# A change to a kernel

A Trainium2 kernel in Tile. Each change is traced through the code before it is run; then its result is given, and at the end why.

## The inputs

The reference program's inputs, by name, type and shape:

~~~text
x: float32 [8, 256, 1024]
itok_B_0_23: int32 [8]
itok_B_2_6: int32 [8]
itok_B_4_50: int32 [8]
itok_B_3_7: int32 [8]
L0_cond_W: float32 [1024, 1024]
L0_cond_b: float32 [1024]
L0_cond_lora_As: float32 [32, 1024, 16]
L0_cond_lora_Bs: float32 [32, 16, 1024]
L1_cond_W_gate: float32 [2752, 1024]
L1_cond_W_up: float32 [2752, 1024]
L1_cond_W_down: float32 [1024, 2752]
L1_cond_A_gate: float32 [1, 16, 16, 1024]
L1_cond_B_gate: float32 [1, 16, 2752, 16]
L1_cond_A_up: float32 [1, 16, 16, 1024]
L1_cond_B_up: float32 [1, 16, 2752, 16]
L1_cond_A_down: float32 [1, 16, 16, 2752]
L1_cond_B_down: float32 [1, 16, 1024, 16]
L2_cond_A: float32 [64, 1024, 16]
L2_cond_B: float32 [64, 16, 1024]
L3_cond_A: float32 [8, 1024, 16]
L3_cond_B: float32 [8, 16, 1024]
~~~

## The kernel

This version passes the check below. Parts that the changes do not touch are left out, as marked.

~~~python
from collections import defaultdict, deque
from contextlib import ExitStack
import concourse.bass as bass
import concourse.tile as tile
from concourse import mybir
from concourse._compat import with_exitstack
F32 = mybir.dt.float32
I32 = mybir.dt.int32
AF = mybir.ActivationFunctionType
ALU = mybir.AluOpType
P = 128
D = 1024
NC = D // P
HC = NC // 2
NB = 8
S = 256
R = 16
SLOTS1 = 16
SLOTS2 = 64
TB = 1024
BB = TB // S
NBLK = NB * S // TB
NN = TB // 512
F = 2752
FC = 21
# ... lines 26 to 34 stand in the diff
NBIG = 22
@with_exitstack
def kernel_body(
    ctx: ExitStack,
    tc: tile.TileContext,
    xT: bass.AP,
    tok0: bass.AP,
    tok1: bass.AP,
    tok2: bass.AP,
    tok3: bass.AP,
    w0: bass.AP,
    b0: bass.AP,
    a0: bass.AP,
# ... lines 48 to 53 stand in the diff
    au: bass.AP,
    ad: list,
    bgu: list,
    bd: bass.AP,
    a23: bass.AP,
    a2s: bass.AP,
    bb2: bass.AP,
    bb3: bass.AP,
    outT: bass.AP,
):
# ... lines 64 to 71 left out
    dram = ctx.enter_context(tc.tile_pool(name="dram", bufs=1, space=bass.MemoryType.DRAM))
    ps_a = ctx.enter_context(tc.tile_pool(name="ps_a", bufs=2, space=bass.MemoryType.PSUM))
    ps_b = ctx.enter_context(tc.tile_pool(name="ps_b", bufs=1, space=bass.MemoryType.PSUM))
    ps_c = ctx.enter_context(tc.tile_pool(name="ps_c", bufs=1, space=bass.MemoryType.PSUM))
    ps_l = ctx.enter_context(tc.tile_pool(name="ps_l", bufs=4, space=bass.MemoryType.PSUM))
    def big(name):
        return upool.tile([P, BIG], F32, tag="u", name=name)
    def bank(pool, name):
        return pool.tile([P, 512], F32, tag=pool.name, name=name)
    ids = const.tile([P, 4, NB], I32, tag="ids", name="ids")
    for j, tok in enumerate((tok0, tok1, tok2, tok3)):
# ... lines 83 to 103 left out
    nc.vector.tensor_scalar(off_a, ids, float(P), part_f, op0=ALU.mult, op1=ALU.add)
    pairs = ids.rearrange("p l (k q) -> p l k q", q=2)
# ... lines 106 to 153 left out
    def gather_a(table, layer, blk, name, pool=apool, tag="a", width=NC * R):
# ... lines 155 to 166 left out
        nc.vector.scalar_tensor_tensor(t, ps, scale, mask, op0=ALU.mult, op1=ALU.mult)
# ... lines 168 to 173 left out
    def shrink(a, src, scale, name):
        ps = bank(ps_l, name)
# ... lines 176 to 180 left out
    def expand(ps, b, i, t, lo, hi, start=False):
# ... lines 182 to 189 left out
    def copy(dst, src, scale=1.0):
        nc.scalar.activation(dst, src, AF.Identity, scale=scale)
    units = []
    pending = []
    beside = deque()
    class Unit:
        def __init__(self, name, emit, share):
            self.name, self.emit, self.share = name, emit, share
            self.ahead = []
            units.append(self)
        def before(self, k, slot, f):
            self.ahead.append((k, slot, f))
        def at(self, slot, f):
            self.ahead.append((0, slot, f))
    def flush():
        while pending:
            pending.pop(0)()
    def weight_sums(engine, a11, a12, a21, a22, s):
        w = a11.shape[-1]
        s2, s3, s4 = (s[:, j * w : (j + 1) * w] for j in range(3))
        engine.tensor_sub(s3, a11, a21)
        engine.tensor_add(a21, a21, a22)
        engine.tensor_sub(s2, a21, a11)
        engine.tensor_sub(s4, a12, s2)
        return {1: a11, 2: a12, 3: s4, 4: a22, 5: a21, 6: s2, 7: s3}
    def token_sums(b11, b12, b21, b22, t1, t2, t3, t4):
        nc.vector.tensor_sub(t3, b22, b12)
        nc.vector.tensor_sub(t1, b12, b11)
# ... lines 218 to 233 stand in the diff
            self.raw, self.sums, self.tok, self.c = {}, {}, {}, {}
            self.units = []
            for s in range(len(ORDER)):
                u = Unit(f"{name}_{s}", lambda at, s=s: self.step(s, at), share[ORDER[s]])
                u.before(2 if nq == 1 else 1, 0, lambda s=s: self.load_tok(s))
                u.before(1, 1, lambda s=s: self.inner_sums(s))
                self.units.append(u)
            first = self.units[0]
            first.before(3, 0, lambda: (self.load("B11"), self.load("B12")))
            first.before(2, 0, lambda: self.load("B22"))
            first.before(1, 0, lambda: self.load("B21"))
            self.units[0].at(2, lambda: self.outer("T3", "B22", "B12", "sub"))
            self.units[1].at(3, lambda: self.outer("B12", "B12", "B11", "sub"))
            self.units[2].at(2, lambda: self.outer("B11", "T3", "B11", "add"))
            self.units[4].at(2, lambda: self.outer("B21", "B21", "B11", "sub"))
        ENDS = {2: (0, 0, "E"), 6: (0, 1, "Z"), 7: (1, 1, "Y"), 4: (1, 0, "X")}
        KEY = {1: "B11", 2: "B21", 3: "B22", 5: "B12", 6: "B11", 7: "T3", 4: "B21"}
        def load(self, key):
            t = big(f"w_{self.name}_{key}")[:, : self.nq * 1024]
            self.raw[key] = t
            self.load_raw(key, t)
        def load_tok(self, s):
            i = ORDER[s]
            self.tok[i] = []
            for kk in range(2):
                t = big(f"tk_{self.name}_{s}_{kk}")[:, : 7 * S]
                nc.sync.dma_start(out=t, in_=toks[self.blk][PLACE[i], kk])
                self.tok[i].append(t)
        def weights(self, i):
            return self.raw[self.KEY[i]].rearrange("p (q s m) -> p q s m", q=self.nq, s=4)
        def outer(self, out, a, b, op):
            if out not in self.raw:
                self.raw[out] = big(f"w_{self.name}_{out}")[:, : self.nq * 1024]
            f = nc.gpsimd.tensor_sub if op == "sub" else nc.gpsimd.tensor_add
            for q in range(self.nq):
                c = slice(q * 1024, (q + 1) * 1024)
                f(self.raw[out][:, c], self.raw[a][:, c], self.raw[b][:, c])
        def inner_sums(self, s):
            i = ORDER[s]
            w = self.weights(i)
            t = big(f"sw_{self.name}_{s}")[:, : self.nq * 1024]
            t = t.rearrange("p (s q m) -> p s q m", s=4, q=self.nq)
            m11, m12, m21, m22 = (w[:, :, j, :] for j in range(4))
            s1, s2, s3, s4 = (t[:, j] for j in range(4))
            nc.gpsimd.tensor_add(s1, m21, m22)
            nc.gpsimd.tensor_sub(s2, s1, m11)
            nc.gpsimd.tensor_sub(s3, m11, m21)
            nc.gpsimd.tensor_sub(s4, m12, s2)
            self.sums[i] = {1: m11, 2: m12, 3: s4, 4: m22, 5: s1, 6: s2, 7: s3}
# ... lines 283 to 304 stand in the diff
                1: ("X", None),
                2: ("E", "X"),
                3: ("Z", None),
                5: ("Y", None),
                6: ("X", "X"),
                7: ("X", "X"),
                4: ("X", "X"),
            }[i]
            if to not in self.c:
                self.result(to)
            out = self.c[to]
            old = self.c[base] if base else None
            def view(c, r, k):
                return c[:, :, r, 1 - k, :]
            def first(r, k, ps):
                if old is None:
                    copy(view(out, r, k), ps)
                else:
                    nc.vector.tensor_add(view(out, r, k), view(old, r, k), ps)
            def more(r, k, ps):
                nc.vector.tensor_add(view(out, r, k), view(out, r, k), ps)
                whole(r, k)
# ... lines 327 to 332 left out
            pa = half(ps_a, "pa")
# ... lines 334 to 336 left out
            pc = half(ps_c, "pc")
# ... lines 338 to 348 left out
            pb = half(ps_b, "pb")
# ... lines 350 to 355 left out
            def last():
                block(pa, 4)
                first(1, 0, pa)
                whole(1, 0)
                if i in self.ENDS:
# ... lines 361 to 366 stand in the diff
    def prepare_tokens(blk, kk, h):
        def add(cost, f):
            beside.append((cost, f))
        t = {}
        def outer():
            for n in ("sa", "sb"):
                t[n] = big(f"{n}_{blk}_{kk}").rearrange("p (i c t) -> p i c t", i=2, c=2)
        flat = [x.rearrange("p i c t -> p i (c t)") for x in h]
        def v(n, i):
            return t[n][:, i].rearrange("p c t -> p (c t)")
        add(0, outer)
        add(1.22, lambda: nc.vector.tensor_add(v("sa", 0), flat[1][:, 0], flat[1][:, 1]))
        add(1.22, lambda: nc.vector.tensor_sub(v("sa", 1), v("sa", 0), flat[0][:, 0]))
        add(1.22, lambda: nc.vector.tensor_sub(v("sb", 0), flat[0][:, 0], flat[1][:, 0]))
        add(1.22, lambda: nc.vector.tensor_sub(v("sb", 1), flat[0][:, 1], v("sa", 1)))
        def inner(n, get, place, count):
            def start():
                b = get().rearrange("p i c (j t) -> p i (c j) t", j=2)
                t[n, "b"] = b
                t[n, "t"] = big(f"tt_{n}_{blk}_{kk}")[:, : count * 1024].rearrange(
                    "p (i s t) -> p i s t", i=count, s=4
# ... lines 388 to 398 left out
            cost = 0.42 if count == 1 else 0.69
            sub, plus = nc.vector.tensor_sub, nc.vector.tensor_add
            b12, b11, b22, b21 = (b_(j) for j in range(4))
            t1, t2, t3, t4 = (t_(j) for j in range(4))
            add(0, start)
            add(cost, lambda: op(sub, 2, b22, b12))
            add(cost, lambda: op(sub, 0, b12, b11))
            add(cost, lambda: op(plus, 1, t3, b11))
            add(cost, lambda: op(sub, 3, b21, t2))
            def store():
                nc.sync.dma_start(
                    out=toks[blk][place : place + count, kk, :, 3 * S :].rearrange("i p t -> p i t"),
                    in_=t[n, "t"].rearrange("p i s t -> p i (s t)"),
                )
            add(0, store)
        inner("h0", lambda: h[0], 0, 2)
        inner("sa", lambda: t["sa"], 2, 2)
        inner("sb", lambda: t["sb"], 4, 2)
        inner("h1", lambda: h[1][:, 1:2], 6, 1)
# ... lines 418 to 426 stand in the diff
        st = sts[blk]
        def load_x():
            st["x"] = xs = [[None] * NN for _ in range(NC)]
            t = {}
            for n in range(NN):
                for h in range(2):
                    t[n, h] = big(f"x_{blk}_{n}_{h}").rearrange("p (c t) -> p c t", c=HC)
                for i, k in enumerate(arrival):
                    xs[k][n] = t[n, k // HC][:, k % HC, :]
# ... lines 436 to 441 left out
        def sum_x(c):
            xs = st["x"]
            t = big(f"xt_{blk}_{c}").rearrange("p (j t) -> p j t", j=4)
            b = xs[c] + xs[c + HC]
            token_sums(*b, *(t[:, j] for j in range(4)))
            st.setdefault("xm", {})[c] = {
                1: b[0], 2: b[2], 3: b[3], 4: t[:, 3], 5: t[:, 0], 6: t[:, 1], 7: t[:, 2]
            }
        def x1(k, n):
            key = "x1", n, k % 2
            if key not in st:
                st[key] = big(f"x1_{blk}_{n}_{k % 2}").rearrange(
                    "p (i c t) -> p i c t", i=2, c=2
                )
            return st[key][:, k // HC, (k // 2) % 2, :]
        def load_w(o):
            t = big(f"w0_{blk}_{o}").rearrange("p (j k) -> p j k", j=2)
            for j in range(2):
                nc.sync.dma_start(out=t[:, j], in_=w0[o + j * HC].rearrange("p c m -> p (c m)"))
            st["w", o] = t
# ... lines 462 to 468 stand in the diff
            nc.vector.scalar_tensor_tensor(
                x1(k, n), ps, bias[:, k : k + 1], st["x"][k][n], op0=ALU.add, op1=ALU.add
            )
        def more(k, n, ps):
            nc.vector.tensor_add(x1(k, n), x1(k, n), ps)
        def finished(kk):
            for n in range(NN):
                nc.sync.dma_start(
                    out=x1d[blk][n, kk], in_=st["x1", n, kk].rearrange("p i c t -> p (i c t)")
                )
            if blk == 0:
                prepare_tokens(blk, kk, [st["x1", n, kk] for n in range(NN)])
        def plain(o, at):
            p, x = o + HC, st["x"]
            pss = {}
            at(0)
            for n in range(NN):
                for j in (o, p):
                    pss[j, n] = bank((ps_a, ps_l)[n], f"pp_{blk}_{j}_{n}")
                for i, c in enumerate(arrival):
# ... lines 489 to 507 left out
        def job(o, at):
            p = o + HC
            w, moving = st["ws", o], [st["xm"][c] for c in range(HC)]
            n = f"0_{blk}_{o}"
            at(0)
            flush()
            pa, pc = bank(ps_a, f"pa_{n}"), bank(ps_c, f"pc_{n}")
            product(pa, w, moving, 1, True)
            with_bias(o, 0, pa)
            at(1)
            product(pc, w, moving, 5, True)
            with_bias(p, 1, pc)
            at(2)
            product(pa, w, moving, 6)
            with_bias(o, 1, pa)
            at(3)
            product(pc, w, moving, 3)
            at(4)
            product(pa, w, moving, 7)
            more(p, 1, pa)
            at(5)
            pb = bank(ps_b, f"pb_{n}")
            product(pb, w, moving, 2, True)
            at(6)
            product(pa, w, moving, 4)
            pl = bank(ps_l, f"pl_{n}")
            b, t = st["b0"], st["t0"]
            expand(pb, b, o, t, 0, 64)
            expand(pc, b, o, t, 64, 128)
            expand(pa, b, p, t, 0, 64)
            expand(pl, b, p, t, 64, 128, start=True)
            more(o, 0, pb)
            more(o, 1, pc)
            with_bias(p, 0, pa)
            more(p, 1, pl)
            at(7)
        for i, o in enumerate((0, 2, 1, 3)):
            if blk == 0 and i == 0:
                u = Unit("0_plain", lambda at, o=o: plain(o, at), 0)
                u.before(1, 0, lambda o=o: load_w(o))
                u.before(1, 0, load_x)
                for c in range(HC):
                    u.before(1, 0, lambda c=c: sum_x(c))
            else:
                u = Unit(f"0_{blk}_{o}", lambda at, o=o: job(o, at), 1.3)
                u.before(1, 0, lambda o=o: load_w(o))
                u.before(1, 3, lambda o=o: sum_w(o))
                if i == 0:
                    u.before(1, 0, load_x)
                    for c in range(HC):
                        u.before(1, 4 + c // 2, lambda c=c: sum_x(c))
# ... lines 559 to 564 stand in the diff
            const.tile([P, 512], F32, tag=f"td{n}", name=f"td_{blk}_{n}") for n in range(NN)
        ]
        def tables(g):
            b = bgpool.tile([P, 2, NN, P], F32, tag="bg", name=f"bgu_{blk}_{g}")
            for table in range(2):
                for n in range(NN):
# ... lines 571 to 577 left out
        def shrink_hidden(g, n, h):
            a, chunks = st["ad", g]
            ps = bank(ps_l, f"pd_{blk}_{g}_{n}")
            for r in range(len(h)):
                shrink_into(ps, r, a, chunks, r, n, h[r], True, True)
            rows, td = slice(0, 32 * len(h)), st["td"][n]
            if g == REST:
                nc.vector.memset(td, 0.0)
            nc.vector.tensor_add(td[rows], td[rows], ps[rows])
        def expand_gu(table, n, g, r, ps, cols=slice(0, P), outs=slice(0, P)):
# ... lines 588 to 596 left out
        def job(g):
            held = {}
            def raw(key, t):
                nc.sync.dma_start(out=t, in_=wgu[g][int(key[1]) - 1, int(key[2]) - 1])
            def done(n, table, c):
                c = c.rearrange("p q i j t -> p (q i) (j t)")
                lo = {}
                def lora():
                    for r in range(4):
                        lo[r] = bank(ps_l, f"pl_{blk}_{g}_{n}_{table}_{r}")
                        expand_gu(table, n, g, r, lo[r])
                last = (n, 1 - table) in held
                other = held.get((n, 1 - table))
                held[n, table] = c
                def each(f, *get):
                    for r in range(4):
                        beside.append((0.69, lambda r=r: f(*(x(r) for x in get))))
                def at(t):
                    return lambda r: t[:, r]
                def bank_of(r):
                    return lo[r]
                add_, mul = nc.vector.tensor_add, nc.vector.tensor_mul
                beside.append((0, lora))
                if table == 1:
                    each(add_, bank_of if last else at(c), at(c), bank_of)
                else:
                    for r in range(4):
                        beside.append((0.69, lambda r=r: add_(c[:, r], c[:, r], lo[r])))
                        beside.append(
                            (0, lambda r=r: nc.scalar.activation(lo[r], c[:, r], AF.Sigmoid))
                        )
                    each(mul, bank_of if last else at(c), at(c), bank_of)
# ... lines 629 to 642 stand in the diff
            held = {}
            def raw(key, t):
                kh, table = int(key[1]) - 1, int(key[2]) - 1
                if table == 0:
                    nc.sync.dma_start(out=t, in_=wrem[kh, 0])
                    return
                nc.sync.dma_start(out=t[:, :512], in_=wrem[kh, 1, :, :512])
                w = t[:, 512:].rearrange("p (c m) -> p c m", m=P)
                for j in range(2):
                    a = st["agu"][j].rearrange("p b (r c) -> p c (b r)", c=NC)
                    nc.scalar.copy(
                        w[:, :, j * BB * R : (j + 1) * BB * R], a[:, kh * HC : (kh + 1) * HC, :]
                    )
            def done(n, table, c):
                c = c.rearrange("p q i j t -> p (q i) (j t)")
                held[n, table] = c
                if (n, 1 - table) not in held:
                    return
                g, u = held[n, 0], held[n, 1]
# ... lines 662 to 666 left out
                def spread(j):
                    src = slice(64 * j + 32 * n, 64 * j + 32 * n + 32)
                    ps = bank(ps_l, f"pt_{blk}_{n}_{j}")
# ... lines 670 to 674 left out
                def lora():
# ... lines 676 to 679 left out
                    for j in range(2):
                        half = slice(FR * j, FR * j + FR)
# ... lines 682 to 686 left out
                left = slice(0, FR)
# ... lines 688 to 690 left out
                def multiply(to, x, y):
                    beside.append((0.69, lambda: nc.vector.tensor_mul(to(), x(), y())))
                beside.append((0, lora))
                beside.append((0.69, lambda: nc.vector.tensor_add(g[:, 0], g[:, 0], lo[0])))
                beside.append((0.69, lambda: nc.vector.tensor_add(u[:, 0], u[:, 0], lo[1])))
                beside.append((0.69, lambda: nc.vector.tensor_add(g[:, 1], g[:, 1], lo[2])))
                beside.append((0, gates))
                for a, b, c in ((g[:, 0], 0, slice(0, P)), (g[left, 1], 2, left)):
                    multiply(lambda b=b, c=c: lo[b][c], lambda a=a: a, lambda b=b, c=c: lo[b][c])
                multiply(lambda: hr[:, 0, n], lambda: u[:, 0], lambda: lo[0])
                multiply(lambda: hr[left, 1, n], lambda: u[left, 1], lambda: lo[2][left])
                beside.append((1.2, hidden))
            q = Quads(blk, f"1_{blk}_r", 1, raw, done, SHARE_REST)
            def shrink_tables():
                st["agu"] = [
                    gather_a(t, 1, blk, f"agu_{blk}_{j}") for j, t in enumerate((ag, au))
                ]
            q.units[0].ahead.insert(0, (3, 0, shrink_tables))
            q.units[0].before(2, 0, lambda: tables(REST))
        rest()
        for g in range(REST):
# ... lines 712 to 734 stand in the diff
                t = big(f"ht_{blk}_{g}").rearrange("p (j t) -> p j t", j=4)
# ... lines 736 to 744 stand in the diff
                for j in range(2)
# ... lines 746 to 752 stand in the diff
                }
                for k in range(2)
            ]
        def rank_rows():
            for n in range(NN):
                rows = slice(64 + 32 * n, 96 + 32 * n)
                t = big(f"rr_{blk}_{n}").rearrange("p (r t) -> p r t", r=4)[rows]
                for r in range(4):
                    copy(t[:, r], st["td"][n][32 * r : 32 * r + 32], 0.5)
                nc.vector.tensor_add(t[:, 0:2], t[:, 0:2], t[:, 2:4])
                nc.vector.tensor_add(t[:, 0], t[:, 0], t[:, 1])
                nc.vector.tensor_mul(st["hr"][rows, 1, n], t[:, 0], mask[rows])
        def load_w(o, g):
            t = big(f"wd_{blk}_{g}_{o}")
# ... lines 767 to 773 stand in the diff
                gather(wr, bd, off_d[:, blk : blk + 1])
                nc.sync.dma_start(out=wr[:FR], in_=wrest)
# ... lines 776 to 791 stand in the diff
            pa, pc = bank(ps_a, f"pa_{n}"), bank(ps_c, f"pc_{n}")
            product(pa, w, moving, 1, True)
            more(o, 0, pa)
            at(1)
            product(pc, w, moving, 5, True)
            more(p, 1, pc)
            at(2)
            flush()
            at(3)
            product(pa, w, moving, 6)
            more(o, 1, pa)
            at(4)
            product(pc, w, moving, 3)
            more(o, 1, pc)
            at(5)
            pb = bank(ps_b, f"pb_{n}")
            product(pb, w, moving, 2, True)
            more(o, 0, pb)
            at(6)
            product(pa, w, moving, 7)
            more(p, 1, pa)
            at(7)
            def last():
                product(pa, w, moving, 4)
                more(p, 0, pa)
            pending.append(last)
        def tables23():
# ... lines 819 to 823 left out
            ps = bank(ps_l, f"pba_{blk}")
            for c in range(NC):
                for n in range(NN):
                    both = slice(2 * n * R, 2 * (n + 1) * R)
# ... lines 828 to 842 left out
        def shrink23(chunks):
            if chunks[0] == 0:
                st["p23"] = bank(ps_l, f"p23_{blk}")
            for c in chunks:
                for r in range(4):
                    shrink_into(
                        st["p23"],
                        r,
                        (st["b2"], st["b3"])[r % 2],
                        NC,
                        c,
                        r // 2,
                        st["x2"][c][r // 2],
                        c == 0,
                        c == NC - 1,
                    )
        def last_layers():
            flush()
            x2 = st["x2"]
            shrink23([HC - 1, NC - 1])
            ps = st["p23"]
            t = rank_out(ps, 1.0, f"t2_{blk}")
            nc.tensor.matmul(ps, st["ba"], t, start=False, stop=True, skip_group_check=True)
            t = rank_out(ps, 1.0, f"t23_{blk}")
            for o in range(NC):
                pss = [bank(ps_l, f"p23_{blk}_{o}_{n}") for n in range(NN)]
                for n in range(NN):
                    expand(pss[n], st["a23"], o, t, 64 * n, 64 * n + 64, start=True)
                for n in range(NN):
                    nc.vector.tensor_add(x2[o][n], x2[o][n], pss[n])
                    at = blk * TB + n * 512
                    nc.scalar.dma_start(
                        out=outT[o * P : (o + 1) * P, at : at + 512], in_=x2[o][n]
                    )
        def next_tokens(kk):
            h = []
            for n in range(NN):
                t = big(f"xn_{blk}_{n}_{kk}")
# ... lines 881 to 904 stand in the diff
    for blk in range(NBLK):
        gate_up(blk)
        down_projection(blk)
    hooks = defaultdict(list)
    for i, u in enumerate(units):
        for k, slot, f in u.ahead:
            hooks[(i - k, slot) if i >= k else (-1, 0)].append(f)
    for f in hooks[-1, 0]:
        f()
    for i, u in enumerate(units):
        def at(slot):
            for f in hooks.pop((i, slot), ()):
                f()
            spent = 0
            while beside and spent < u.share:
                cost, f = beside.popleft()
                f()
                spent += cost
# ... lines 923 to 939 left out
def kernel(**inputs):
# ... lines 941 to 949 left out
    down = g["L1_cond_W_down"].T
    a_down = g["L1_cond_A_down"][0].transpose(0, 2, 1)
    def expand_gu(f0, f1):
        t = np.stack([x[:, :, f0:f1] for x in (bg, bu)])
        t = np.pad(t, ((0, 0), (0, 0), (0, 0), (0, 4 * P - (f1 - f0))))
        return np.ascontiguousarray(t.reshape(-1, P))
    def quads(tables, q):
        w = np.stack(tables).reshape(2, 2, 2, 2, P, q, 2, P)
        w = w.transpose(1, 0, 4, 5, 6, 2, 3, 7)
        return np.ascontiguousarray(w.reshape(2, 2, P, -1))
    def shrink_down(lo, hi):
        a = a_down[:, lo:hi]
        return _shrink(np, np.pad(a, ((0, 0), (0, -(hi - lo) % P), (0, 0))))
    def pairs(f0, f1):
        w = _weight(np, down[f0 * P : f1 * P])
        w = np.stack([w[:HC], w[HC:]], 1)
        w = w.transpose(0, 2, 1, 3, 4)
# ... lines 967 to 972 stand in the diff
        "xT": np.ascontiguousarray(g["x"].reshape(NB * S, D).T),
        "tok0": g["itok_B_0_23"],
        "tok1": g["itok_B_2_6"],
        "tok2": g["itok_B_4_50"],
        "tok3": g["itok_B_3_7"],
        "w0": _weight(np, g["L0_cond_W"].T),
        "b0": np.ascontiguousarray(g["L0_cond_b"].reshape(NC, P).T),
        "a0": _shrink(np, g["L0_cond_lora_As"]),
        "bb0": expands(g["L0_cond_lora_Bs"]),
        "wgu": [
# ... lines 983 to 989 stand in the diff
        "ad": [shrink_down(lo, hi) for lo, hi in _groups()],
        "bgu": [expand_gu(lo, hi) for lo, hi in _groups()],
        "bd": expands(g["L1_cond_B_down"][0].transpose(0, 2, 1)),
        "a23": np.concatenate([expands(g[f"L{i}_cond_A"].transpose(0, 2, 1)) for i in (2, 3)]),
        "a2s": _shrink(np, g["L2_cond_A"]),
        "bb2": _shrink(np, g["L2_cond_B"].transpose(0, 2, 1)),
        "bb3": _shrink(np, g["L3_cond_B"].transpose(0, 2, 1)),
# ... lines 997 to 999 left out
    def declare(name, a):
        sent[name] = np.ascontiguousarray(a)
        return nc.dram_tensor(
            name, a.shape, mybir.dt.from_np(a.dtype), kind="ExternalInput"
        ).ap()
    for name, a in arrays.items():
        if isinstance(a, list):
            args[name] = [declare(f"in_{name}_{i}_dram", part) for i, part in enumerate(a)]
# ... lines 1008 to 1015 left out
~~~

## The check

Each version is built for the chip and then run in the instruction-level simulator with its race detector on. The run must end, and the outputs must be finite and agree with the reference within bounds. A version can fail by a data race, a semaphore race, a deadlock, NaN or inf, wrong values, a read of memory that it has not written, or a refusal by the build. The simulator fills memory that was never written with NaN and refuses most reads of bytes that still belong to an earlier tile. Tile gives a tile its slot at its first write; tiles of one tag take their slots in the order in which the code first writes them, while other ready work may be reordered; a deadlock over slots is found when the kernel is built. The race detector takes semaphore waits and drains, with what follows from them, as order. Queue order serves between TensorE's matmuls and transposes, except in the row-tile case below; on another engine it does not order a compute instruction's write after an earlier compute instruction's read, whatever the distance. It also counts as data races, when nothing orders them, two engines on one PSUM bank and 32-partition quadrant, reads included; two matmuls from different row tiles of one tiling mode into one bank and quadrant; and two Pool instructions in which different Q7 cores both read or both write the same 16 partitions, the cores being counted from each operand's start partition. A wait on an engine's compute instruction covers its earlier compute instructions. Most reads of SBUF or PSUM bytes last written under another tensor's name are refused, padding included.

## Change 1, to the kernel above

~~~diff
--- before.py
+++ after.py
@@ -26,9 +26,12 @@
 FR = F - FC * P
 GROUPS = ((0, 4), (4, 8), (8, 12), (12, 16), (16, 20), (20, 21))
 REST = len(GROUPS) - 1
+KQ = 4
 PLACE = {1: 0, 2: 1, 5: 2, 6: 3, 7: 4, 3: 5, 4: 6}
 SLOT = {1: 0, 3: 1, 2: 2, 5: 3, 6: 4, 7: 5, 4: 6}
 ORDER = (1, 2, 3, 5, 6, 7, 4)
+HPLACE = {1: 0, 2: 1, 3: 2, 5: 3, 6: 4, 7: 5, 4: 6}
+WPLACE = {5: 0, 6: 1, 7: 2, 3: 3}
 SHARE = {1: 1.1, 2: 0.8, 3: 1.1, 5: 0.7, 6: 0.3, 7: 0.3, 4: 0.8}
 SHARE_REST = {1: 0.5, 2: 0.3, 3: 0.5, 5: 0.3, 6: 0.2, 7: 0.2, 4: 0.3}
 BIG = 2048
@@ -48,6 +51,7 @@
     bb0: bass.AP,
     wgu: list,
     wrem: bass.AP,
+    wd2: bass.AP,
     wd: list,
     wrest: bass.AP,
     ag: bass.AP,
@@ -218,16 +222,17 @@
         nc.vector.tensor_add(t2, t3, b11)
         nc.vector.tensor_sub(t4, b21, t2)
     def product(ps, w, moving, j, start=False):
-        for k, m in enumerate(moving):
+        for k, (v, m) in enumerate(zip(w, moving)):
             nc.tensor.matmul(
                 ps,
-                w[j][:, k * P : (k + 1) * P],
+                v[j],
                 m[j],
                 start=start and k == 0,
                 stop=k == len(moving) - 1,
                 skip_group_check=True,
             )
     class Quads:
+        deep = 2
         def __init__(self, blk, name, nq, load_raw, done, share):
             self.blk, self.name, self.nq = blk, name, nq
             self.load_raw, self.done = load_raw, done
@@ -283,22 +288,28 @@
         def result(self, key):
             t = big(f"c_{self.name}_{key}")[:, : self.nq * 1024]
             self.c[key] = t.rearrange("p (q i j t) -> p q i j t", q=self.nq, i=2, j=2)
+        def operands(self, i):
+            w, tok = self.sums.pop(i), self.tok.pop(i)
+            return (
+                lambda j, q, kk: w[j][:, q, kk * P : (kk + 1) * P],
+                lambda j, kk: tok[kk][:, SLOT[j] * S : (SLOT[j] + 1) * S],
+            )
         def step(self, s, at):
             i, nq = ORDER[s], self.nq
             n = f"{self.name}_{s}"
-            w, tok = self.sums.pop(i), self.tok.pop(i)
+            w, tok = self.operands(i)
             def half(pool, name):
                 t = pool.tile([P, 512], F32, tag=pool.name, name=f"{name}_{n}")
                 return t[:, : nq * S].rearrange("p (q t) -> p q t", q=nq)
             def block(ps, j, start=False):
                 for q in range(nq):
-                    for kk in range(2):
+                    for kk in range(self.deep):
                         nc.tensor.matmul(
                             ps[:, q, :],
-                            w[j][:, q, kk * P : (kk + 1) * P],
-                            tok[kk][:, SLOT[j] * S : (SLOT[j] + 1) * S],
+                            w(j, q, kk),
+                            tok(j, kk),
                             start=start and q == 0 and kk == 0,
-                            stop=kk == 1,
+                            stop=kk == self.deep - 1,
                             skip_group_check=True,
                         )
             to, base = {
@@ -361,6 +372,92 @@
                     n, table, key = self.ENDS[i]
                     self.done(n, table, self.c.pop(key))
             pending.append(last)
+    class Down(Quads):
+        deep = KQ
+        LIE = {1: (0, 0), 5: (0, 1), 6: (1, 0), 3: (1, 1), 2: (2, 0), 7: (2, 1)}
+        def __init__(self, blk, name, done):
+            self.blk, self.name, self.nq, self.done = blk, name, 2, done
+            self.c, self.w, self.h, self.both, self.ps, self.left = {}, {}, {}, {}, {}, {}
+            self.units = []
+            for s in range(len(ORDER)):
+                u = Unit(f"{name}_{s}", lambda at, s=s: self.step(s, at), 0.7)
+                u.before(2, 5, lambda s=s: self.load_first(s))
+                u.before(1, 0, lambda s=s: self.load_second(s))
+                u.before(1, 1, lambda s=s: self.sum_weights(s))
+                u.before(1, 2, lambda s=s: self.sum_later(s))
+                u.at(0, lambda s=s: self.sum_now(s))
+                self.units.append(u)
+        def source(self, i, k):
+            c = slice(k * 1024, (k + 1) * 1024)
+            if i in WPLACE:
+                return wsum[WPLACE[i], :, c]
+            return wd2[{1: 0, 2: 1, 4: 3}[i], :, c]
+        def tiles(self, kind, s, count):
+            return [
+                big(f"{kind}{j}_{self.name}_{s}").rearrange("p (a c) -> p a c", a=2)
+                for j in range(count)
+            ]
+        def load_first(self, s):
+            i = ORDER[s]
+            w, h = self.tiles("dw", s, 2), self.tiles("dh", s, 2)
+            self.w[s], self.h[s] = w, h
+            tok = hk[self.blk][HPLACE[i]]
+            nc.sync.dma_start(out=w[0][:, 0], in_=self.source(i, 0))
+            nc.sync.dma_start(out=w[0][:, 1], in_=self.source(i, 2))
+            nc.sync.dma_start(out=h[0], in_=tok[:, 0:2])
+            nc.sync.dma_start(out=h[1][:, 1], in_=tok[:, 3])
+        def load_second(self, s):
+            i = ORDER[s]
+            self.w[s] += self.tiles("dx", s, 1)
+            self.h[s] += self.tiles("dk", s, 1)
+            both = self.both[s] = self.tiles("db", s, 1)[0]
+            nc.sync.dma_start(out=both[:, 1], in_=self.source(i, 3))
+            nc.sync.dma_start(out=self.w[s][2][:, 0], in_=self.source(i, 1))
+            nc.sync.dma_start(out=self.h[s][2][:, 0], in_=hk[self.blk][HPLACE[i]][:, 2])
+        def sum_weights(self, s):
+            w = self.w[s]
+            a11, a21, a12, a22 = w[0][:, 0], w[0][:, 1], w[2][:, 0], self.both[s][:, 1]
+            s2, s4, s3 = w[1][:, 0], w[1][:, 1], w[2][:, 1]
+            nc.gpsimd.tensor_sub(s3, a11, a21)
+            nc.gpsimd.tensor_add(a21, a21, a22)
+            nc.gpsimd.tensor_sub(s2, a21, a11)
+            nc.gpsimd.tensor_sub(s4, a12, s2)
+        def sum_later(self, s):
+            self.left[s] = 4
+            for k in range(4):
+                beside.append((1.4, lambda k=k: self.sum_tokens(s, k)))
+        def sum_now(self, s):
+            while self.left[s]:
+                beside.popleft()[1]()
+        def sum_tokens(self, s, k):
+            self.left[s] -= 1
+            h, both = self.h[s], self.both[s]
+            c = slice(k // 2 * 512, k // 2 * 512 + 512)
+            b11, b12, b21, b22 = h[0][:, 0, c], h[0][:, 1, c], h[2][:, 0, c], h[1][:, 1, c]
+            if k % 2 == 0:
+                t1 = self.ps[s] = bank(ps_l, f"pt_{self.name}_{s}_{k}")
+                copy(t1, b12)
+                nc.vector.tensor_sub(h[2][:, 1, c], b22, t1)
+                nc.vector.tensor_sub(t1, t1, b11)
+                copy(b12, t1)
+            else:
+                t1, t2 = self.ps[s], bank(ps_l, f"pu_{self.name}_{s}_{k}")
+                nc.vector.tensor_sub(t2, b22, t1)
+                copy(h[1][:, 0, c], t2)
+                nc.vector.tensor_sub(both[:, 0, c], b21, t2)
+        def operands(self, i):
+            s = ORDER.index(i)
+            w, h, both = self.w[s], self.h[s], self.both[s]
+            def place(tiles, j, a):
+                if j == 4:
+                    return both[:, a]
+                t, b = self.LIE[j]
+                return tiles[t][:, b]
+            def weights(j, q, kk):
+                return place(w, j, 1).rearrange("p (k q m) -> p k q m", k=KQ, q=2)[:, kk, q]
+            def tokens(j, kk):
+                return place(h, j, 0).rearrange("p (k t) -> p k t", k=KQ)[:, kk]
+            return weights, tokens
     toks = [
         dram.tile([7, 2, P, 7 * S], F32, tag=f"toks{b}", name=f"toks{b}") for b in range(NBLK)
     ]
@@ -418,9 +515,22 @@
     x1d = [
         dram.tile([NN, 2, P, BIG], F32, tag=f"x1d{b}", name=f"x1d{b}") for b in range(NBLK)
     ]
-    hd = [
-        dram.tile([len(GROUPS), NN, P, BIG], F32, tag=f"hd{b}", name=f"hd{b}") for b in range(NBLK)
+    hd = [dram.tile([NN, P, BIG], F32, tag=f"hd{b}", name=f"hd{b}") for b in range(NBLK)]
+    hk = [
+        dram.tile([7, P, 4, KQ * S], F32, tag=f"hk{b}", name=f"hk{b}") for b in range(NBLK)
     ]
+    wsum = dram.tile([4, P, 2 * BIG], F32, tag="wsum", name="wsum")
+    def sum_down(c):
+        t = big(f"wo_{c}").rearrange("p (j c) -> p j c", j=4)
+        cols = slice(c * 512, (c + 1) * 512)
+        nc.gpsimd.dma_start(out=t, in_=wd2[:, :, cols].rearrange("j p c -> p j c"))
+        a11, a12, a21, a22 = (t[:, j] for j in range(4))
+        nc.gpsimd.tensor_add(a22, a21, a22)
+        nc.gpsimd.tensor_sub(a21, a11, a21)
+        nc.gpsimd.tensor_sub(a11, a22, a11)
+        nc.gpsimd.tensor_sub(a12, a12, a11)
+        for j, x in enumerate((a22, a11, a21, a12)):
+            nc.gpsimd.dma_start(out=wsum[j, :, cols], in_=x)
     sts = [{} for _ in range(NBLK)]
     arrival = [c + h for c in range(HC) for h in (0, HC)]
     def layer0(blk):
@@ -462,7 +572,10 @@
         def sum_w(o):
             t = st["w", o]
             a = [t[:, j, h * 512 : (h + 1) * 512] for j in (0, 1) for h in (0, 1)]
-            st["ws", o] = weight_sums(nc.vector, *a, big(f"sw0_{blk}_{o}"))
+            w = weight_sums(nc.vector, *a, big(f"sw0_{blk}_{o}"))
+            st["ws", o] = [
+                {j: x[:, c * P : (c + 1) * P] for j, x in w.items()} for c in range(HC)
+            ]
         def first_shrink():
             st["t0"] = shrink(st["a0"], st["x"], 2.0, f"t0_{blk}")
         def with_bias(k, n, ps):
@@ -559,6 +672,9 @@
                     u.at(4, first_shrink)
             if i % 2:
                 u.at(8, lambda kk=o % 2: finished(kk))
+            if blk or i:
+                for c in ((), (0, 1), (2,), (), (), (3,), (4, 5), (6, 7))[blk * HC + i]:
+                    u.at(1, lambda c=c: sum_down(c))
     def gate_up(blk):
         st = sts[blk]
         st["td"] = [
@@ -629,14 +745,56 @@
                 if last:
                     u = c if table == 1 else other
                     each(mul, at(u), at(other), bank_of)
+                    def send(place, t, kh):
+                        nc.sync.dma_start(
+                            out=hk[blk][place, :, :, g * S : (g + 1) * S],
+                            in_=t[:, 2 * kh : 2 * kh + 2].rearrange("p r (j t) -> p (r j) t", j=2),
+                        )
                     def store():
-                        nc.sync.dma_start(
-                            out=hd[blk][g, n], in_=u.rearrange("p r t -> p (r t)")
-                        )
+                        if g == KQ:
+                            nc.sync.dma_start(
+                                out=hd[blk][n], in_=u.rearrange("p r t -> p (r t)")
+                            )
+                            return
+                        held["h", n] = u
+                        for kh in (0, 1) if n == 0 else (1,):
+                            send(n + kh, u, kh)
                     beside.append((2.0, store))
                     beside.append(
                         (0.7, lambda: shrink_hidden(g, n, [u[:, r] for r in range(4)]))
                     )
+                    if g == KQ or n == 0:
+                        return
+                    for _ in range(2):
+                        beside.append((9, lambda: None))
+                    ps = {}
+                    def half(kq):
+                        b11, b12 = held["h", 0][:, kq], u[:, kq]
+                        b21, b22 = held["h", 0][:, 2 + kq], u[:, 2 + kq]
+                        def one():
+                            t1 = ps[kq] = bank(ps_l, f"po_{blk}_{g}_{kq}")
+                            copy(t1, b12)
+                            nc.vector.tensor_sub(b12, b22, t1)
+                        def two():
+                            nc.vector.tensor_sub(ps[kq], ps[kq], b11)
+                        def three():
+                            t2 = bank(ps_l, f"pv_{blk}_{g}_{kq}")
+                            nc.vector.tensor_sub(t2, b22, ps[kq])
+                            copy(b22, ps[kq])
+                            copy(b11, t2)
+                            ps[kq] = t2
+                        def four():
+                            nc.vector.tensor_sub(b21, b21, ps[kq])
+                        for f in (one, two, three, four):
+                            beside.append((0.69, f))
+                    def send_sums():
+                        send(HPLACE[7], u, 0)
+                        send(HPLACE[5], u, 1)
+                        send(HPLACE[6], held["h", 0], 0)
+                        send(HPLACE[4], held["h", 0], 1)
+                    half(0)
+                    half(1)
+                    beside.append((0, send_sums))
             q = Quads(blk, f"1_{blk}_{g}", 2, raw, done, SHARE)
             q.units[0].before(3, 0, lambda: tables(g))
         def rest():
@@ -712,23 +870,30 @@
             job(g)
     def down_projection(blk):
         st = sts[blk]
-        def load_x2():
-            st["x2"] = [[None] * NN for _ in range(NC)]
+        st["x2"] = [[None] * NN for _ in range(NC)]
+        x2 = st["x2"]
+        def done(mh, n, c):
+            c = c.rearrange("p q i j t -> p (q i) (j t)")
+            x1 = big(f"x2_{blk}_{mh}_{n}").rearrange("p (c i t) -> p i c t", c=2, i=2)
+            for kk in range(2):
+                nc.sync.dma_start(
+                    out=x1[:, kk],
+                    in_=x1d[blk][n, kk, :, mh * 1024 : (mh + 1) * 1024].rearrange(
+                        "p (c t) -> p c t", c=2
+                    ),
+                )
+            for k in range(HC):
+                x2[mh * HC + k][n] = c[:, k]
+                beside.append(
+                    (0.69, lambda k=k: nc.vector.tensor_add(c[:, k], c[:, k], x1[:, k % 2, k // 2]))
+                )
+        Down(blk, f"d_{blk}", done)
+        def load_h():
+            st["h"] = []
             for n in range(NN):
-                for kk in range(2):
-                    t = big(f"x2_{blk}_{n}_{kk}")
-                    nc.sync.dma_start(out=t, in_=x1d[blk][n, kk])
-                    t = t.rearrange("p (i c t) -> p i c t", i=2, c=2)
-                    for k in range(kk, NC, 2):
-                        st["x2"][k][n] = t[:, k // HC, (k // 2) % 2, :]
-        def load_h(g):
-            if g == REST:
-                return
-            st["h", g] = []
-            for n in range(NN):
-                t = big(f"h_{blk}_{g}_{n}")
-                nc.sync.dma_start(out=t, in_=hd[blk][g, n])
-                st["h", g].append(t.rearrange("p (r t) -> p r t", r=4))
+                t = big(f"h_{blk}_{n}")
+                nc.sync.dma_start(out=t, in_=hd[blk][n])
+                st["h"].append(t.rearrange("p (r t) -> p r t", r=4))
         def sum_h(g):
             if g == REST:
                 h = st["hr"]
@@ -736,9 +901,9 @@
                 b = [h[:, c, n] for c in (0, 1) for n in (0, 1)]
                 t1, t2, t3, t4 = (t[:, j] for j in range(4))
                 token_sums(*b, t1, t2, t3, t4)
-                st["hm", g] = [{1: b[0], 2: b[2], 3: b[3], 4: t4, 5: t1, 6: t2, 7: t3}]
+                st["hm"].append({1: b[0], 2: b[2], 3: b[3], 4: t4, 5: t1, 6: t2, 7: t3})
                 return
-            h = st["h", g]
+            h = st["h"]
             b = [h[n][:, 2 * i : 2 * i + 2, :] for i in (0, 1) for n in (0, 1)]
             ta, tb = (
                 big(f"ht_{blk}_{g}_{j}").rearrange("p (j c t) -> p j c t", j=2, c=2)
@@ -746,7 +911,7 @@
             )
             t1, t2, t3, t4 = ta[:, 0], tb[:, 0], ta[:, 1], tb[:, 1]
             token_sums(*b, t1, t2, t3, t4)
-            st["hm", g] = [
+            st["hm"] = [
                 {
                     1: b[0][:, k], 2: b[2][:, k], 3: b[3][:, k],
                     4: t4[:, k], 5: t1[:, k], 6: t2[:, k], 7: t3[:, k],
@@ -767,7 +932,7 @@
             k = 1 if g == REST else 2
             nc.sync.dma_start(
                 out=t[:, : (2 if g == REST else 4) * k * P],
-                in_=wd[g][o].rearrange("p c m -> p (c m)"),
+                in_=wd[g - KQ][o].rearrange("p c m -> p (c m)"),
             )
             if g == REST and o == 0:
                 wr = st["wr"] = big(f"wr_{blk}")[:, :D]
@@ -776,16 +941,20 @@
             st["w", o, g] = t
         def sum_w(o, g):
             t, p = st["w", o, g], o + HC
+            k = 1 if g == REST else 2
             if g == REST:
                 wr = st["wr"]
                 a = t[:, :P], wr[:, o * P : (o + 1) * P], t[:, P : 2 * P], wr[:, p * P : (p + 1) * P]
             else:
                 a = [t[:, j * 2 * P : (j + 1) * 2 * P] for j in range(4)]
-            st["ws", o, g] = weight_sums(nc.gpsimd, *a, t[:, 1024:])
-        def job(o, g, at):
-            p, x2 = o + HC, st["x2"]
-            w, moving = st["ws", o, g], st["hm", g]
-            n = f"2_{blk}_{g}_{o}"
+            w = weight_sums(nc.gpsimd, *a, t[:, 1024:])
+            st.setdefault(("wt", o), []).extend(
+                {j: x[:, c * P : (c + 1) * P] for j, x in w.items()} for c in range(k)
+            )
+        def job(o, at):
+            p = o + HC
+            w, moving = st["wt", o], st["hm"]
+            n = f"2_{blk}_{o}"
             def more(k, j, ps):
                 nc.vector.tensor_add(x2[k][j], x2[k][j], ps)
             at(0)
@@ -881,24 +1050,21 @@
                 nc.sync.dma_start(out=t, in_=x1d[blk + 1][n, kk])
                 h.append(t.rearrange("p (i c t) -> p i c t", i=2, c=2))
             prepare_tokens(blk + 1, kk, h)
-        for g in range(len(GROUPS)):
-            for o in range(HC):
-                u = Unit(f"2_{blk}_{g}_{o}", lambda at, o=o, g=g: job(o, g, at), 0.4)
+        for o in range(HC):
+            u = Unit(f"2_{blk}_{o}", lambda at, o=o: job(o, at), 0.6)
+            for g in (KQ, REST):
                 u.before(2, 0, lambda o=o, g=g: load_w(o, g))
                 u.before(1, 3, lambda o=o, g=g: sum_w(o, g))
-                if blk + 1 < NBLK and g in (1, 3) and o == 1:
-                    u.at(0, lambda g=g: next_tokens(g // 2))
-                if o == 0:
-                    u.before(3, 0, lambda g=g: load_h(g))
-                    if g == 0:
-                        u.before(1, 0, load_x2)
-                    if g == REST:
-                        u.before(3, 4, rank_rows)
-                    u.before(1, 4, lambda g=g: sum_h(g))
-                    if g == REST:
-                        u.before(4, 5, tables23)
-                elif g == REST:
-                    u.at(5, lambda o=o: shrink23([o - 1, o - 1 + HC]))
+            if o == 0:
+                u.before(3, 4, rank_rows)
+                u.before(2, 0, load_h)
+                u.before(1, 2, lambda: sum_h(KQ))
+                u.before(1, 5, lambda: sum_h(REST))
+                u.before(2, 5, tables23)
+            else:
+                u.at(5, lambda o=o: shrink23([o - 1, o - 1 + HC]))
+            if blk + 1 < NBLK and o < 2:
+                u.at(0, lambda o=o: next_tokens(o))
         units[-1].at(9, last_layers)
     for blk in range(NBLK):
         layer0(blk)
@@ -967,6 +1133,8 @@
         return np.ascontiguousarray(w.reshape(HC, P, -1, P))
     whole = FC * P
     last = slice(whole - P, whole)
+    down2 = down[: KQ * 4 * P].reshape(KQ, 2, 2, P, 2, 2, 2, P)
+    down2 = down2.transpose(4, 1, 3, 6, 2, 0, 5, 7)
     g_rest = np.concatenate([gate[:, last], gate[:, whole:], up[:, whole:]], 1)
     u_rest = np.concatenate([up[:, last], np.zeros((D, P), up.dtype)], 1)
     arrays = {
@@ -983,7 +1151,8 @@
             quads([gate[:, f0 * P : f1 * P], up[:, f0 * P : f1 * P]], 2) for f0, f1 in GROUPS[:-1]
         ],
         "wrem": quads([g_rest, u_rest], 1),
-        "wd": [pairs(f0, f1) for f0, f1 in GROUPS],
+        "wd2": np.ascontiguousarray(down2.reshape(4, P, -1)),
+        "wd": [pairs(f0, f1) for f0, f1 in GROUPS[KQ:]],
         "wrest": np.ascontiguousarray(down[whole:]),
         "ag": _shrink(np, g["L1_cond_A_gate"][0].transpose(0, 2, 1)),
         "au": _shrink(np, g["L1_cond_A_up"][0].transpose(0, 2, 1)),
~~~

### Trace

1. The diff, hunk by hunk.
- Constants: KQ=4, HPLACE, WPLACE. New input wd2.
- `product` zips a list of per-chunk dicts. `Quads` gains `deep` and `operands`.
- New class `Down`: seven units, share 0.7, tag "u" tiles dw/dh/dx/dk/db, ps_l banks pt/pu.
- DRAM: hd shrinks to [NN,P,BIG]; hk [7,P,4,1024] and wsum [4,P,4096] are new; `sum_down` fills wsum.
- layer0: `sum_w` returns a list; sum_down hooks sit at slot 1.
- gate_up: `store` sends to hk, and `half` makes token sums in place through ps_l po/pv.
- down_projection: `done` loads x1, `load_h` and `sum_h` serve KQ and REST. The job units drop from 24 (share 0.4) to 4 (share 0.6), and `next_tokens` moves to o=0 and o=1.
- Host: down2, and wd cut to groups 4 and 5.

2. Does `product` still read the same operands? Layer 0 builds `{j: x[:, c*P:(c+1)*P]}` for c in 0..3, and moving has 4 entries. In the down job, wt[o] gets 2 dicts from KQ and 1 from REST; hm is set to 2 by `sum_h(KQ)` at slot 2 and extended at slot 5. The counts are 3 and 3.

3. Is down2 laid out as `source` reads it? Axes (g, kh, ki, p, mh, q, mi, m) become (mh, kh, p, mi, ki, g, q, m). Chunk k = 2·mi+ki is 1024 wide and read as "(k q m)". source 0, 1, 2, 3 are then a11, a12, a21, a22, and `{1: 0, 2: 1, 4: 3}` is A11, A12, A22.

4. Are the outer weight sums right? `sum_down` leaves a22=A21+A22, a21=A11-A21, a11=S1-A11, a12=A12-S2. They are stored at 0..3 as (a22, a11, a21, a12), which matches WPLACE 5, 6, 7, 3. The hook table runs c=0,1 / 2 / 3 / 4,5 / 6,7, so all 8 column blocks are written before any Down unit.

5. `Down` operands. LIE 5 is w[0][:,1], a21 after the in-place add, and h[0][:,1], b12 after `copy(b12, t1)`. LIE 6 is s2 and t2; 3 is s4 and b22; 7 is s3 and t3; 4 is both[:,1]=a22 and both[:,0]=t4. Token sums: t2 = b22-t1 equals b22-b12+b11. Every `tensor_sub` there has at most one PSUM input. Pool works on SBUF only, over all 128 partitions.

6. hk contents: n=0 sends places 0 and 1, n=1 sends place 2, and `send_sums` sends t3 to 5, t1 to 3, t2 to 4, t4 to 6, as HPLACE asks. `half` reads `held["h", 0]` at once, inside `done`. Has the queued `store` of n=0 run? Its `done` comes in the flush of unit i=7; after it stand eight 0.69 items. The i=7 unit runs one per call and the i=4 unit (0.8) two per call, so it has run before the flush after i=4.

7. Slots of tag "u": at Down s=4 there are 7+7+3 operand tiles and 4 results. The seven of the current step are released without any later tile, so no cycle shows in the printed lines.

8. `done` of Down: x1 views "(c i t)" and takes kk=k%2, c=k//2 of half mh. This matches the x1 placement `[:, k // HC, (k // 2) % 2]`.

9. `next_tokens` now runs at `if blk + 1 < NBLK and o < 2: u.at(0, ...)`. Its work is queued on `beside`, and the stores to toks[1] are queued too: `add(0, store)`. Who reads toks[1] first? After down_projection(0) come the units of gate_up(1), `rest()` first. Its Quads has nq=1, so `u.before(2 if nq == 1 else 1, 0, ... load_tok(s))` puts load_tok(0) two units before rest unit 0. The four job units directly precede it, so the hook lies at job o=2, slot 0. It reads `toks[1][PLACE[1]=0, kk]` for kk=0 and 1, all 7·S columns.

10. Run the queue by hand. `at` runs hooks first, then `while beside and spent < u.share` with share 0.6. A 1.22 or 0.69 item ends a call; two 0.42 items fit one call.
- kk=0 queued at job 0 slot 0: outer sums 4 calls, h0 4, sa 4, sb 4, h1 2, that is 18 calls.
- The last Down result is finished by the flush in job 0 and adds four 0.69 items, 4 calls.
- kk=1 queued at job 1 slot 0: 4 outer calls, then 4 for h0 before its `store`.
The h0 store of kk=1 thus needs about 18+4+8 = 30 calls after job 0 slot 0.

11. Calls available: a job prints at(0)..at(7); slots 8 and 9 may be called in left-out runner lines. At 10 calls per unit at most, jobs 0 and 1 give no more than 20. At job 2 slot 0 the kk=0 list is not even finished (22 calls with the adds), and nothing of kk=1 has been emitted.

12. Could something else drain the queue? `sum_now` pops by force, but only in Down units, all before job 0. The job has `flush()`, which empties `pending`, not `beside`. The share is fixed. The zero-cost start, which may store the first columns, stands behind the same queue. Before the change the two calls were at units 5 and 13 of 24 and the read at unit 22, which left at least 72 calls after the second; the compression removed that room.

13. Consequence: the DMA `in_=toks[self.blk][PLACE[i], kk]` with blk=1, kk=1 precedes its write in code. Tile sees no earlier writer of those bytes, so the later store only waits for the read. toks[1] has its own tag and the kk=1 half was never written. The tile tk_…_0_1 would receive filler.

14. Remaining: load_h at Down 5 slot 0 follows the hd stores, the last of them queued in Down 0; rank_rows at Down 4 slot 4 follows g=4's shrink_hidden. No race stands out.

15. Weighing: the layouts and algebra close. The one fault is fixed by the emission order, so it holds on every schedule: block 1's first token load takes the kk=1 half of toks1 before anything writes it. The forecast is a read of never-written memory; NaN is the form in which it could otherwise be reported. The left-out runner lines are the only reserve.

Verdict before the run: it reads memory that it has not written, or goes out of bounds (chance of passing: 14 in 100).

### Result

The version produced NaN or inf.

~~~text
NonfiniteError: toks1_153 has 229376 nan elements, 100%
~~~

## Trying a fix

Steps 9 to 13 found it: 229376 = P·7·S = 128·1792, one whole `load_tok` DMA from `toks1`. A drain at job 2 slot 0 must precede it. Same slip: `shrink23` at job 1 slot 5 reads `x2[0][1]` while its `x1` add waits behind `next_tokens(0)`; slot 3 cures that.

~~~diff
--- before.py
+++ after.py
@@ -1065,5 +1065,10 @@
                 u.at(5, lambda o=o: shrink23([o - 1, o - 1 + HC]))
             if blk + 1 < NBLK and o < 2:
-                u.at(0, lambda o=o: next_tokens(o))
+                u.at(3, lambda o=o: next_tokens(o))
+            if blk + 1 < NBLK and o == 2:
+                def drain():
+                    while beside:
+                        beside.popleft()[1]()
+                u.at(0, drain)
         units[-1].at(9, last_layers)
     for blk in range(NBLK):
~~~

Job 2's own hook runs before the rest unit's `load_tok(0)`, so every store to `toks1` is emitted first. At slot 3 of job 0 the last four `x1` adds stand ahead of the token work. The risk is tag "u": many tiles open at once, yet the weights of all four jobs are loaded by then, so their products can free slots. Another fault in left-out lines or the Down sums may still show. Chance of passing: 72 in 100.

The patched version gave wrong values.

~~~text
output 0 (8, 256, 1024): relative error 9.124e-01 (under 2e-2 is asked for); farthest at (2, 128, 444): 19.086851119995117 for -22.304155349731445
~~~

### A second try, on top of the first

The NaN of `toks1` is gone, and a fault it hid shows; of the first cause, only the tile name was off, since the late add concerned `x2[4][0]`. Point (2, 128, 444) is block 0, n=1, j=0. `step` writes inner column k at `c[:, :, r, 1 - k, :]`, so column 1 is token half j=1; `prepare_tokens` agrees with `b12, b11, b22, b21`. `send` stores hk in `(r j)` order, yet `load_first` and `load_second` take indices 0, 1, 2, 3 as b11, b12, b21, b22, so j=0 is column 1. Each 256-token half of the down product therefore lands on its neighbouring batch. Step 5 checked the algebra, not this order. The loads must bring 1, 0, 3, 2. Mending them leaves `view`, which `Quads` shares, and `LIE` alone.

~~~diff
--- before.py
+++ after.py
@@ -405,6 +405,7 @@
             nc.sync.dma_start(out=w[0][:, 0], in_=self.source(i, 0))
             nc.sync.dma_start(out=w[0][:, 1], in_=self.source(i, 2))
-            nc.sync.dma_start(out=h[0], in_=tok[:, 0:2])
-            nc.sync.dma_start(out=h[1][:, 1], in_=tok[:, 3])
+            nc.sync.dma_start(out=h[0][:, 0], in_=tok[:, 1])
+            nc.sync.dma_start(out=h[0][:, 1], in_=tok[:, 0])
+            nc.sync.dma_start(out=h[1][:, 1], in_=tok[:, 2])
         def load_second(self, s):
             i = ORDER[s]
@@ -414,5 +415,5 @@
             nc.sync.dma_start(out=both[:, 1], in_=self.source(i, 3))
             nc.sync.dma_start(out=self.w[s][2][:, 0], in_=self.source(i, 1))
-            nc.sync.dma_start(out=self.h[s][2][:, 0], in_=hk[self.blk][HPLACE[i]][:, 2])
+            nc.sync.dma_start(out=self.h[s][2][:, 0], in_=hk[self.blk][HPLACE[i]][:, 3])
         def sum_weights(self, s):
             w = self.w[s]
~~~

With b11 and b21 from j=1 and b12 and b22 from j=0, `view` puts each product back on its own tokens. A swap between batches fits a relative error near 0.9. The weights, `wsum`, the outer sums and the `x1` view recount correctly. One more DMA per step fills the same tile and adds no slot. What remains is a second wrong value in left-out lines, or a race that the early values hid. Chance of passing: 87 in 100.

The patched version passed the check.

The passing run bears out both faults: the queued token stores emitted too late, and the reversed column order in the `Down` loads. The move to slot 3 was never run alone, so the late `x1` add is not proven; the patched version was not run on a chip. The patch cures both and keeps the whole change. It gives up spreading the token work left at job 2 slot 0. `load_tok` could drain until its stores exist. `view` is a local function of `step`; made a method of `Quads`, it could be overridden in `Down`.

## Why change 1 failed

The first fault is a DRAM read emitted before its write. `next_tokens` only queues block 1's token work on `beside`, and the read is a hook tied to a unit. Tile orders a read only after writers already traced, and the check fills unwritten memory with NaN. Before the change the read came nine units after the second `next_tokens`, with 0.4 of share in each call. A chip would be harmed too: the DMA would fetch whatever DRAM held, and the later store cannot help.

The second fault is one of naming. A class that inherits an output view must name its operands' column halves as that view does. In the kernel before the change only the gate tokens met `1 - k`; the down jobs wrote through `more` and never used that view.

A third hazard follows from the same queue rule: `x1` is added in place into `x2`, so the add must be emitted before `shrink23` reads those chunks.

The trace in hindsight. The cause forecast was right; the checker reported it as NaN. Steps 9 to 11 decided it, by setting the calls available against those needed. The ten calls per unit rest on left-out runner lines; eight would strengthen the finding. Step 11 is wrong on its own figures where it says that "the kk=0 list is not even finished": that list takes 18 of the 20 calls, and the 22 include the four adds queued behind it. That nothing of kk=1's queued work has been emitted still holds, and it is what decides.

Step 15 is false: "The layouts and algebra close" and "The one fault". Step 8 checked how the results meet `x1`, but not which token half each inner column of `Down` stood for. The first try's run, with the NaN gone, showed that exchange as wrong values, and the patched version removed it. Step 10 counted the four adds behind the kk=0 list, but no step set them against `shrink23`'s hook. Step 7's conclusion holds: the version with change 1 was built without a deadlock over slots, and so was the patched version, which emits the token work at other places.

To carry over. When units are merged or a queue's share changes, count the calls between queueing work, a DRAM store or an in-place add, and emitting its first reader. When a class inherits an output view, check its column order against the new operands.
